# A change to a kernel

A Trainium2 kernel in raw Bass for eight cores. Each change is traced through the code before it is run; then its result is given, and at the end why.

## The inputs

From the reference program:

~~~python
kernel_name = 'mk_sandwich_d1_jaxref_2048_5f0d7f'
def setup_inputs(seed: int = 0):
    np.random.seed(seed)
    _w = jnp.asarray
    def _L0_attn_setup():
        import jax, jax.numpy as jnp
        import numpy as np
        import math
        D = 256
        N = 2048
        B = 8
        N_PLUS_1 = 2048
        key = jax.random.key(seed)
        k1, k2, k3, k4, k5 = jax.random.split(key, 5)
        scale = 1.0 / math.sqrt(D)
        return {'Z_in': jax.random.normal(k1, (B, D + 1, N), dtype=jnp.float32), 'A_l': jax.random.normal(k2, (D, D), dtype=jnp.float32) * scale, 'r_l': jax.random.normal(k3, (1,), dtype=jnp.float32), 'B_l': jax.random.normal(k4, (D, D), dtype=jnp.float32) * scale, 'C_l': jax.random.normal(k5, (D, D), dtype=jnp.float32) * scale}
    _L0_attn_in = _L0_attn_setup()
    def _L0_ffn_setup():
        import jax, jax.numpy as jnp
        import numpy as np
        HIDDEN = 2048
        INTER = 5632
        B, S = (2, 2048)
        def _ternary(key, shape):
            return jax.random.randint(key, shape, -1, 2).astype(jnp.float32)
        key = jax.random.key(seed)
        ks = jax.random.split(key, 7)
        x = jax.random.normal(ks[0], (B, S, HIDDEN), dtype=jnp.float32)
        gate_w = _ternary(ks[1], (INTER, HIDDEN))
        up_w = _ternary(ks[2], (INTER, HIDDEN))
        down_w = _ternary(ks[3], (HIDDEN, INTER))
        gate_s = jax.random.uniform(ks[4], (INTER,), minval=0.01, maxval=0.1, dtype=jnp.float32)
        up_s = jax.random.uniform(ks[5], (INTER,), minval=0.01, maxval=0.1, dtype=jnp.float32)
        down_s = jax.random.uniform(ks[6], (HIDDEN,), minval=0.01, maxval=0.1, dtype=jnp.float32)
        return {'x': x, 'gate_w': gate_w, 'up_w': up_w, 'down_w': down_w, 'gate_s': gate_s, 'up_s': up_s, 'down_s': down_s}
    _L0_ffn_in = _L0_ffn_setup()
    _d = {
        "L0_attn_Z_in": _L0_attn_in["Z_in"],
        "L0_attn_A_l": _L0_attn_in["A_l"],
        "L0_attn_r_l": _L0_attn_in["r_l"],
        "L0_attn_B_l": _L0_attn_in["B_l"],
        "L0_attn_C_l": _L0_attn_in["C_l"],
        "L0_ffn_gate_w": _L0_ffn_in["gate_w"],
        "L0_ffn_up_w": _L0_ffn_in["up_w"],
        "L0_ffn_down_w": _L0_ffn_in["down_w"],
        "L0_ffn_gate_s": _L0_ffn_in["gate_s"],
        "L0_ffn_up_s": _L0_ffn_in["up_s"],
        "L0_ffn_down_s": _L0_ffn_in["down_s"],
    }
    _x0 = _d["L0_attn_Z_in"]
    _d["L0_attn_Z_in"] = jax.random.normal(jax.random.fold_in(jax.random.key(seed), 1), (4, 2048, 2048), dtype=_x0.dtype)
    del _x0
    return _d
~~~

## The kernel

This version passes the check below. Parts that the changes do not touch are left out, as marked.

~~~python
from contextlib import ExitStack
import numpy as np
import ml_dtypes
import concourse.bass as bass
import concourse.mybir as mybir
from concourse.bass_utils import run_bass_kernel_spmd
F32 = mybir.dt.float32
BF16 = mybir.dt.bfloat16
AF = mybir.ActivationFunctionType
ALU = mybir.AluOpType
AX = mybir.AxisListType
P = 128
D = 2048
R = 1024
DT = R // P
NT = D // P
MQ = 512
NQ = D // MQ
J = 256
II = 5632
IT = II // P
HT = D // P
EPS = 1e-5
ORD = [2, 3, 0, 1, 4, 5, 6, 7]
BLKS = [6] * 6 + [8]
BASE = [sum(BLKS[:b]) for b in range(len(BLKS))]
NB = len(BLKS)
WS = 3
HS = 10
NM = IT
# ... lines 31 to 35 left out
PROD = {1: (A11, B11), 2: (A12, B21), 3: (S4, B22), 4: (A22, T4),
        5: (S1, T1), 6: (S2, T2), 7: (S3, T3)}
FULL, HEAD, REST = range(3)
COLS = (slice(0, MQ), slice(0, MQ - P), slice(MQ - P, MQ))
EARLY = 2
C_RL, C_MK, C_OM, C_LM, C_GS, C_US = 0, 1, 9, 17, 18, 62
C_N = 106
def build_nc():
    nc = bass.Bass("TRN2", target_bir_lowering=False,
                   dynamic_dma_scratch_size=4096)
    t_x = nc.dram_tensor("x", [R, D], F32, kind="ExternalInput")
    t_xf = nc.dram_tensor("xcol", [DT - 2, P, NT, P], F32, kind="ExternalInput")
    t_xtop = nc.dram_tensor("xtop", [J, D], F32, kind="ExternalInput")
    t_bc = nc.dram_tensor("bc", [P, 3, 2, J], F32, kind="ExternalInput")
    t_cpk = nc.dram_tensor("cpk", [P, C_N], F32, kind="ExternalInput")
    t_idm = nc.dram_tensor("idm", [P, 2, P], BF16, kind="ExternalInput")
    t_gu = nc.dram_tensor("gu", [NM, P, 4, R], F32, kind="ExternalInput")
    t_dw = nc.dram_tensor("dw", [2, IT, P, 2, MQ], F32, kind="ExternalInput")
    t_ds = nc.dram_tensor("dsr", [P, D], F32, kind="ExternalInput")
    t_y = nc.dram_tensor("y", [R, D], F32, kind="ExternalOutput")
    t_mu = nc.dram_tensor("mu", [DT - 2, P], F32, kind="Internal")
    t_c21 = nc.dram_tensor("c21", [4, P, R], F32, kind="Internal")
    es = ExitStack()
    glob = ExitStack()
    def sb(name, shape, dtype=F32, stack=glob):
        return stack.enter_context(nc.sbuf_tensor(name, shape, dtype))
# ... lines 62 to 100 left out
    def views(size, *groups):
        out = []
        for group in groups:
            with ExitStack() as s:
                out.append([sb(n, sh, dt, s) for n, sh, dt in group])
        sb(f"hold{nc.sbuf_base}", [P, size // 4])
        return out
    ((vp, lc, pc), (stg,), (hdn, tmp)) = views(
# ... lines 109 to 112 left out
        [("hdn", [P, HS, R], BF16), ("tmp", [P, 4, MQ], F32)])
    ((_, bcb, amixb, gT, Xn, V, mub, _, att),
     (bop, _, acch, stage, dT),
     (x1r, junk, _, accl), (_, dwm), (_, wx, tmpe, wse)) = views(
        122880,
        [("padA", [P, 32768 // 4], F32),
         ("bcb", [P, 2, 2, J], BF16), ("amixb", [P, 2, J], BF16),
         ("gT", [P, 2, J], BF16),
         ("Xn", [P, 2, D], BF16), ("V", [P, 2, D], BF16),
         ("mub", [P, 2, P], F32), ("padD", [P, 3072 // 4], F32), ("att", [P, NT, D], BF16)],
        [("bop", [P, 7, 8, MQ], BF16), ("padH", [P, 4, R], F32),
         ("acch", [P, 4, D], F32), ("stage", [P, 2, MQ], F32),
# ... lines 125 to 128 left out
        [("padK", [P, 73728 // 4], F32), ("wx", [P, 4, R], BF16),
         ("tmpe", [P, 7, MQ], F32), ("wse", [P, EARLY, R], BF16)])
    ((xf, xT, xr), (wr, ws, sg, dwr, dS), (_, dwl), (_, dsB)) = views(
        70656,
        [("xf", [P, 3, NT, P], F32), ("xT", [P, 3, NT, P], BF16),
         ("xr", [P, 4, D], F32)],
        [("wr", [P, WS, 4, R], BF16), ("ws", [P, 2, 2, R], BF16),
# ... lines 136 to 141 left out
    ps = psum.enter_context(nc.psum_tensor("ps", [P, 8, MQ], F32))
    GB = (6, 7)
    def t0_bank(k):
        return {5: 2, 6: 1}.get(k, k % 4)
    XT_D = (0, 1, 4, 5, 6, 7)
    def xc_by(i, nt=NT - 1):
        k = XT_D.index(i)
        return 4 * k + nt // 4 + 1
    def lt_by(i):
        return a_lt, 2 * i + 2
    def sem(name):
        return es.enter_context(nc.semaphore(name))
# ... lines 154 to 163 left out
    d_y = [sem(f"d_y{k}") for k in range(4)]
    d_xf = [sem(f"d_xf{s}") for s in range(3)]
    d_mo, d_mb = sem("d_mo"), sem("d_mb")
    p_lt, a_lt, v_xc = sem("p_lt"), sem("a_lt"), sem("v_xc")
    d_wx = sem("d_wx")
    p_g, p_v, p_s, p_xt, p_m = (sem(n) for n in (
        "p_g", "p_v", "p_s", "p_xt", "p_m"))
    p_p, p_d = sem("p_p"), sem("p_d")
    v_eps, v_idle, v_own, v_mv, v_g, v_nb, v_xn, v_v, v_att = (
# ... lines 173 to 189 left out
    ATT_A = [(0, 2, 3, 5, 7), (0, 2, 4, 6), (0, 2, 4, 6), (0, 2, 4, 6)]
    def att_by(n):
        on_a = sum(p in ATT_A[q] for q in range(4) for p in range(8)
                   if 8 * q + p <= n)
        if n % 8 in ATT_A[n // 8]:
            return a_att, on_a
        return v_att, n + 1 - on_a + (n == 31)
    def pair_bank(n):
        q, p = n // 8, n % 8
        return (4, 6, 0)[n % 3 if q < 2 else (p + 1) % 2]
    MIX = [(0, 0), (0, 1), (0, 2), (1, 0), (1, 1), (0, 3), (1, 2), (1, 3)]
    MIX += [(i, q) for i in range(2, DT) for q in range(NQ)]
    MIX_N = {t: k + 1 for k, t in enumerate(MIX)}
# ... lines 203 to 205 left out
    P_EARLY = [(2, 1, FULL), (2, 2, FULL), (0, 1, FULL), (1, 1, FULL),
# ... lines 207 to 210 left out
    P_N = {t: i + 1 for i, t in enumerate(P_EARLY)}
    def pn(m, k, c=FULL):
        if (m, k, c) in P_N:
            return P_N[m, k, c]
        n = len(P_EARLY)
        if k in (1, 2):
            return n + 7 * (m - 3) + {1: 4, 2: 6}[k]
        n += 7 * (m - 2)
        if m == NM - 1:
            return n + {6: 1, 5: 2, 7: 3, 4: 4, 3: 5}[k]
        return n + {6: 1, 5: 2, 7: 3, 4: 5, 3: 7}[k]
    C_EARLY = [(0, 1, FULL), (1, 1, FULL), (0, 6, HEAD), (1, 6, HEAD),
               (2, 1, FULL), (0, 7, HEAD), (1, 7, HEAD), (0, 6, REST),
               (1, 6, REST), (0, 7, REST), (1, 7, REST)]
    C_N_EARLY = {t: i + 1 for i, t in enumerate(C_EARLY)}
    def cn(m, k, c=FULL):
        if (m, k, c) in C_N_EARLY:
            return C_N_EARLY[m, k, c]
        return len(C_EARLY) + 3 * (m - 2) + {1: 0, 6: 1, 7: 2}[k]
    def tmp_of(m, k):
        if m < EARLY or (m, k) == (EARLY, 1):
            return tmpe[:, 3 * m + {1: 0, 6: 1, 7: 2}[k], :]
        return tmp[:, (3 * (m - 2) + {1: 0, 6: 1, 7: 2}[k] - 1) % 4, :]
    J_EARLY = [(0, 2, FULL), (1, 2, FULL), (0, 7, HEAD), (1, 7, HEAD),
               (0, 3, HEAD), (1, 3, HEAD), (0, 7, REST), (1, 7, REST),
               (0, 3, REST), (1, 3, REST), (2, 2, FULL)]
    J_N = {t: i + 1 for i, t in enumerate(J_EARLY)}
    def jn(m, k, c=FULL):
        if (m, k, c) in J_N:
            return J_N[m, k, c]
        n = len(J_EARLY)
        if k == 2:
            return n + 3 * (m - 3) + 2
        n += 3 * (m - 2)
        if m == NM - 1:
            return n + {7: 1, 3: 2}[k]
        return n + {7: 1, 3: 3}[k]
    H_EARLY = [(0, 0, FULL), (1, 1, HEAD), (1, 0, HEAD), (0, 1, HEAD),
               (1, 1, REST), (1, 0, REST), (0, 1, REST)]
    H_N = {t: i + 1 for i, t in enumerate(H_EARLY)}
    def hn(gi, h, c=REST):
        if gi < 2:
            return H_N[gi, h, FULL if (gi, h) == (0, 0) else c]
        return len(H_EARLY) + 4 * (gi // 2 - 1) + {
            (0, 0): 1, (1, 1): 2, (1, 0): 3, (0, 1): 4}[(gi % 2, h)]
    def wn(m, k):
        return 3 * m + k
    TS = (T1, T2, T3, T4)
    def tn(i, t):
        return 4 * (i - 4) + TS.index(t) + 1
    def banks_of(m):
        if m < EARLY:
            return m, 2 + m
        r = 2 * (m - 2)
        return (4, 6, 7)[r % 3], (4, 6, 7)[(r + 1) % 3]
    def bank_2(m):
        return (6, 7)[m] if m < EARLY else 5
    def w_by(m):
        if m == 3:
            return d_wx, 16
        return d_w[m % WS], 16 * (m // WS + (0 if m % WS == 0 and m > 3 else 1))
    def w_of(m):
        return wx[:, :, :] if m == 3 else wr[:, m % WS, :, :]
    LI_H = {2: (0, 0), 7: (1, 1), 4: (1, 0), 3: (0, 1)}
    LAST = DT - 1
    LB = NB - 1
    def blk_of(gi):
        return next(k for k in range(NB) if gi < BASE[k] + BLKS[k])
    def w_at(m, k):
        if k == S4 and m < EARLY:
            return wse[:, m, :]
        if k in (S1, S4):
            return ws[:, m % 2, 0, :]
        if k == S2:
            return ws[:, m % 2, 1, :]
        return w_of(m)[:, k, :]
    def dw_row(gi, hc):
        k = gi - BASE[LB]
        t = dwl[:, k] if k < 6 else dwm[:, k - 6]
        return t[:, hc % 2, hc // 2, :]
    def unit(m):
        b = blk_of(m)
        n = m - BASE[b]
        return None if b == 0 or n > 3 else 4 * (b - 1) + n
    STEPS = ((A11, B11), (A12, B21), (S2, T2), (S1, T1), (S3, T3), (S4, B22),
             (A22, T4))
    UNITS = 4 * LB
    STEP_V = {0: 1, 1: 2, 2: 3, 3: 4, 4: 5, 5: 6}
    def row(tt, lo=0, hi=D):
        if tt < 4:
            t = acch[:, tt, lo:hi]
        elif hi - lo == D:
            return accl[:, :, tt - 4, :]
        else:
            t = accl[:, lo // R, tt - 4, lo % R:lo % R + hi - lo]
        return halves(t) if hi - lo == D else t
    def halves(t):
        return t.rearrange("p (d c) -> p d c", d=2)
    def sync(e):
        def load_x(i):
            dt = ORD[i]
            e.dma_start(xr[:, i % 4, :],
                        t_x.ap()[dt * P:(dt + 1) * P, :]).then_inc(
                            d_xl[i % 4], 16)
        def store_x1(i):
            dt = ORD[i]
            e.wait_ge(v_x1, i + 1)
            e.dma_start(t_y.ap()[dt * P:(dt + 1) * P, :],
                        xr[:, i % 4, :]).then_inc(d_sp[i], 16)
        for k, (lo, hi) in enumerate([(0, R), (R, D)]):
            for jt in range(2):
                e.dma_start(xr[:, 2 + jt, lo:hi],
                            t_xtop.ap()[jt * P:(jt + 1) * P, lo:hi]).then_inc(
                                d_xt[jt][k], 16)
        e.wait_ge(d_xt[0][1], 16)
        load_x(0)
        e.dma_start(idm[:, :, :], t_idm.ap()).then_inc(d_idm, 16)
        e.dma_start(cpk[:, :], t_cpk.ap()).then_inc(d_cpk, 16)
        load_x(1)
        def load_xf(k):
            if k >= 3:
                e.wait_ge(v_xc, xc_by(XT_D[k - 3]))
            e.dma_start(xf[:, k % 3, :, :], t_xf.ap()[k]).then_inc(
                d_xf[k % 3], 16)
        def mean(i):
            k = XT_D.index(i)
            dt = ORD[i]
            e.wait_ge(v_nmu, i + 1)
            e.dma_start(t_mu.ap()[k].unsqueeze(1),
                        nmu1[:, dt:dt + 1]).then_inc(d_mo, 16)
            if k >= 2:
                e.wait_ge(v_xc, xc_by(XT_D[k - 2]))
            e.wait_ge(d_mo, 16 * (k + 1))
            e.dma_start(mub[:, k % 2, :],
                        t_mu.ap()[k].partition_broadcast(P)).then_inc(d_mb, 16)
        load_xf(0)
        e.dma_start(stg[:, 2, :, :], t_bc.ap()[:, 2]).then_inc(d_amx, 16)
        load_xf(1)
        mean(0)
        e.wait_ge(v_xn, 4)
        load_x(2)
        mean(1)
        e.wait_ge(a_xn, 4)
        load_x(3)
        load_xf(2)
        load_xf(3)
        load_xf(4)
        for p in range(DT):
            if 4 <= p + 2 < DT:
                mean(p + 2)
            if 4 <= p + 3 < DT:
                e.wait_ge(d_sp[p - 1], 16)
                e.wait_ge(a_lnf, p)
                load_x(p + 3)
            if p == 3:
                load_xf(5)
            store_x1(p)
        e.wait_ge(p_p, pn(NM - 3, 3))
        e.dma_start(dsB[:, :], t_ds.ap()).then_inc(d_ds, 16)
        e.wait_ge(p_p, pn(NM - 1, 3))
        e.wait_ge(d_sp[6], 16)
        e.dma_start(x1r[:, 0, :], t_y.ap()[6 * P:7 * P, :]).then_inc(d_xo6, 16)
        e.wait_ge(d_c, 16 * UNITS)
        e.dma_start(accl[:, 0, :, :],
                    t_c21.ap().rearrange("t p c -> p t c")).then_inc(d_cl, 16)
        e.wait_ge(d_sp[7], 16)
        e.dma_start(x1r[:, 1, :], t_y.ap()[7 * P:8 * P, :]).then_inc(d_xo7, 16)
        for k in range(2):
            e.wait_ge(v_st6, k + 1)
            e.dma_start(t_y.ap()[6 * P:7 * P, k * R:(k + 1) * R],
                        row(6, k * R, (k + 1) * R)).then_inc(d_y[k], 16)
        for k in range(4):
            ks = slice(k * MQ, (k + 1) * MQ)
            e.wait_ge(v_st7, k + 1)
            e.dma_start(t_y.ap()[7 * P:8 * P, ks],
                        row(7, k * MQ, (k + 1) * MQ)).then_inc(d_y[k], 16)
        e.wait_ge(d_ya, 96)
        for k in range(4):
            e.wait_ge(d_y[k], 32 if k < 2 else 16)
    def gpsimd(e):
        def load_w(m):
            e.dma_start(w_of(m), t_gu.ap()[m]).then_inc(w_by(m)[0], 16)
        def next_w(m):
            e.wait_ge(v_w4, m + 1)
            e.wait_ge(p_p, pn(m, 4, REST if m < EARLY else FULL))
            load_w(m + 3)
        def load_dw(b, j, p):
            gi = BASE[b] + 2 * p
            e.dma_start(
                dwr[:, j, 2 * p:2 * p + 2, :, :],
                t_dw.ap()[j, gi:gi + 2].rearrange(
                    "t p d c -> p t d c")).then_inc(d_dw[j], 16)
        def load_row(k):
            dst = dwl[:, k] if k < 6 else dwm[:, k - 6]
            e.dma_start(dst, t_dw.ap()[:, BASE[LB] + k].rearrange(
                "j p d c -> p j d c")).then_inc(d_dl[k // 6], 16)
        e.wait_ge(d_xt[0][0], 16)
        e.dma_start(bcb[:, :, :, :], t_bc.ap()[:, 0:2]).then_inc(d_bc, 16)
        for m in range(3):
            e.wait_ge(v_xc, xc_by(m + 5))
            load_w(m)
        e.wait_ge(p_m, MIX_N[(LAST, 3)])
        load_w(3)
        next_w(1)
        e.wait_ge(d_sp[5], 16)
        e.wait_ge(a_lnf, 6)
        load_dw(0, 0, 0)
        load_dw(0, 0, 1)
        for m in range(2, NM):
            b = blk_of(m)
            n = m - BASE[b]
            u = unit(m)
            if b:
                if n < 2:
                    if u == 0:
                        e.wait_ge(d_sp[6], 16)
                        e.wait_ge(a_lnf, 7)
                    if n == 0:
                        load_dw(b - 1, 1, 0)
                        load_dw(b - 1, 1, 1)
                    else:
                        load_dw(b - 1, 1, 2)
                elif b < LB and n < 4:
                    e.wait_ge(p_d, 7 * (4 * b - 2))
                    if n == 2:
                        load_dw(b, 0, 0)
                        load_dw(b, 0, 1)
                    else:
                        load_dw(b, 0, 2)
                elif b == LB and n < 7:
                    e.wait_ge(p_d, 7 * (4 * b - 2) if n < 4 else 28 * b)
                    for k in {2: (0,), 3: (1,), 4: (), 5: (2, 3, 4),
                              6: (5, 6, 7)}[n]:
                        load_row(k)
            if m + 3 < NM:
                next_w(m)
            if m == 2:
                load_dw(0, 0, 2)
            if u is not None:
                e.wait_ge(a_st, u + 1)
                dst = t_c21.ap()[2 * (n % 2):2 * (n % 2) + 2, :,
                                 (n // 2) * MQ:(n // 2 + 1) * MQ].rearrange(
                                     "t p c -> p t c")
                if b == 1:
                    e.dma_start(dst, stage[:, :, :]).then_inc(d_c, 16)
                else:
                    e.dma_start(dst, stage[:, :, :],
                                accum_op=ALU.add).then_inc(d_c, 16)
        for tt in range(6):
            e.wait_ge(a_nrm, tt + 1)
            e.wait_ge(d_sp[ORD.index(tt)], 16)
            e.dma_start(halves(t_y.ap()[tt * P:(tt + 1) * P, :]), row(tt),
                        accum_op=ALU.add).then_inc(d_ya, 16)
    def tensor(e):
        def idle(n):
            for _ in range(n):
                e.matmul(ps[:, 3, :], att[:, NT - 1, 0:P],
                         att[:, NT - 1, 0:MQ], start=True, stop=True)
        def v_mm(q, banks):
            if q == 0:
                e.wait_ge(v_g, 2)
                e.wait_ge(v_xn, 1)
                e.wait_ge(a_xn, 1)
            elif q == 1:
                e.wait_ge(v_xn, 4)
                e.wait_ge(a_xn, 4)
            else:
                e.wait_ge(a_v, q)
                e.wait_ge(v_v, q)
            for jt in range(2):
                for kt in range(2):
                    t = e.matmul(
                        ps[:, banks[jt], :], gT[:, kt, jt * P:(jt + 1) * P],
                        Xn[:, kt, q * MQ:(q + 1) * MQ],
                        start=(kt == 0), stop=(kt == 1))
                t.then_inc(p_v, 1)
        def score_mm(q, nt):
            n = 8 * q + nt // 2
            bk = pair_bank(n) + nt % 2
            if nt == 0:
                e.wait_ge(a_v, q + 1)
                e.wait_ge(v_v, q + 1)
            if q == 0 and nt % 4 == 0:
                e.wait_ge(v_xn, nt // 4 + 1)
                e.wait_ge(a_xn, nt // 4 + 1)
            if nt % 2 == 0:
# ... lines 497 to 506 left out
        def t0_mm(i, q, nt):
            k = MIX_N[(i, q)] - 1
            if nt == 0:
                if i not in XT_D:
                    e.wait_ge(a_xt, i - 1)
                    e.wait_ge(v_xt, i - 1)
# ... lines 513 to 519 left out
                else:
                    e.wait_ge(*att_by(14))
            if i in XT_D and q == 0 and nt % 4 == 0:
                e.wait_ge(v_xc, xc_by(i, nt))
            if i == 0 and nt % 2 == 0:
                e.wait_ge(*att_by(8 * q + nt // 2))
            t = e.matmul(
                ps[:, t0_bank(k), :], xT[:, i % 3, nt, :],
                att[:, nt, q * MQ:(q + 1) * MQ],
                start=(nt == 0), stop=(nt == NT - 1))
            if nt == NT - 1:
                t.then_inc(p_m, 1)
        def t0(i, q):
            for nt in range(NT):
                t0_mm(i, q, nt)
# ... lines 535 to 636 left out
        def down_step(u, k):
# ... lines 638 to 666 left out
            for z in range(2):
                lo = (2 * tp + z) * P
                for p in range(3):
                    even, odd = (BASE[b] + 2 * p) % HS, (BASE[b] + 2 * p + 1) % HS
# ... lines 671 to 674 left out
                    else:
                        lhs = dS[:, (S1, S2, S4).index(ka), p, :]
                    if kb in (B11, B12):
                        rhs = dwr[:, j, 2 * p, kb // B12, :]
                    elif kb in (B21, B22):
                        rhs = dwr[:, j, 2 * p + 1, kb // B22, :]
                    else:
                        rhs = dT[:, (T1, T2, T4).index(kb), p, :]
                    at = lo + (MQ if ka in (A21, A22) else 0)
                    t = e.matmul(
                        ps[:, 2 * (k % 2) + z, :], lhs[:, at:at + P], rhs,
# ... lines 686 to 688 left out
        def down_mm(tt, gi, hc, bk):
            return e.matmul(
                ps[:, bk, :], hdn[:, gi % HS, tt * P:(tt + 1) * P],
                dw_row(gi, hc),
                start=(gi == BASE[LB]), stop=(gi == IT - 1))
        def down_needs(gi, tt):
            e.wait_ge(v_h, hn(gi, tt // 4))
            if tt == 0 and gi == BASE[LB]:
                e.wait_ge(d_dl[0], 96)
            if tt == 0 and gi == IT - 2:
                e.wait_ge(d_dl[1], 32)
# ... lines 700 to 715 left out
        for nt in range(NT):
            score_mm(1, nt)
            if nt == 11:
                v_mm(2, (2, 3))
        def spread(i, q, lo, nt):
            if nt < lo:
                return
            at = -(-(nt - lo) * NT // (NT - lo))
            to = -(-(nt + 1 - lo) * NT // (NT - lo))
            for k in range(at, to):
                t0_mm(i, q, k)
# ... lines 727 to 802 left out
            for hc in range(4):
                t = down_mm(0, gi, hc, hc)
        t.then_inc(p_d, 1)
        for tt in range(1, DT):
            for hc in range(4):
                bk = 4 * (tt % 2) + hc
                if tt == 1:
                    e.wait_ge(*((v_j, jn(NM - 2, 3)), (v_j, jn(NM - 1, 2)),
                                (v_h, hn(IT - 1, 0)),
                                (v_j, jn(NM - 1, 3)))[hc])
                elif tt == 2:
                    e.wait_ge(v_a, 6 * UNITS + 1)
                else:
                    e.wait_ge(v_p, 2 * (tt - 3) + hc // 2 + 1)
                for gi in range(BASE[LB], IT):
                    if tt == 4 and hc == 0:
                        down_needs(gi, tt)
                    t = down_mm(tt, gi, hc, bk)
                t.then_inc(p_d, 1)
    def vector(e):
        own = [0]
        def mine(ins):
            own[0] += 1
            ins.then_inc(v_own, 1)
        def settle():
            e.wait_ge(v_own, own[0])
        def chunk(i, c):
            if c == 0:
                e.wait_ge(d_xl[i % 4], 16 * (i // 4 + 1))
                if i > 0:
                    e.wait_ge(v_nmu, i)
            e.bn_stats(bn6[:, c, :],
                       xr[:, i % 4, c * MQ:(c + 1) * MQ]).then_inc(v_st, 1)
        def ends(i):
            dt = ORD[i]
            e.wait_ge(v_st, 4 * i + 4)
            mine(e.bn_aggr(mv1[:, dt, :],
                           bn6[:, :, :].rearrange("p a b -> p (a b)")))
            settle()
            e.tensor_scalar_mul(nmu1[:, dt:dt + 1], mv1[:, dt, 0:1],
                                -1.0).then_inc(v_nmu, 1)
            mine(e.tensor_scalar(e1[:, dt:dt + 1], mv1[:, dt, 1:2], EPS, EPS,
                                 ALU.add, ALU.mult))
            rl = cpk[:, C_RL:C_RL + 1]
            if dt < 2:
                if i == 2:
                    e.wait_ge(d_cpk, 16)
                e.wait_ge(a_sd, i - 1)
                mine(e.tensor_tensor(
                    sS[:, dt:dt + 1], sd1[:, dt:dt + 1],
                    cpk[:, C_OM + dt:C_OM + dt + 1], ALU.mult))
                settle()
                e.scalar_tensor_tensor(
                    sS[:, dt:dt + 1], cpk[:, C_MK + dt:C_MK + dt + 1], rl,
                    sS[:, dt:dt + 1], ALU.mult, ALU.add).then_inc(v_ss, 1)
            else:
                if i == 0:
                    e.wait_ge(d_cpk, 16)
                e.tensor_tensor(
                    sS[:, dt:dt + 1], cpk[:, C_MK + dt:C_MK + dt + 1], rl,
                    ALU.mult).then_inc(v_ss, 1)
        def v_out(q, banks):
            e.wait_ge(p_v, 2 * q + 2)
            e.tensor_copy(V[:, 1, q * MQ:(q + 1) * MQ],
                          ps[:, banks[1], :]).then_inc(v_v, 1)
        def att_out(n):
            q, p = n // 8, n % 8
            if p in ATT_A[q]:
                return
            bk = pair_bank(n)
            e.wait_ge(p_s, n + 1)
            e.tensor_scalar_max(
                att[:, 2 * p:2 * p + 2, q * MQ:(q + 1) * MQ],
                ps[:, bk:bk + 2, :], 0.0).then_inc(v_att, 1)
            if n == 31:
                e.wait_ge(v_att, att_by(n)[1] - 1)
                e.tensor_scalar(att[:, NT - 1, D - 1:D], att[:, NT - 1, D - 1:D],
                                cpk[:, C_LM:C_LM + 1], None,
                                ALU.mult).then_inc(v_att, 1)
        def xt_out(i):
            e.wait_ge(p_xt, 2 * i - 2)
            src = ps[:, 6:8, :].rearrange("p b c -> p (b c)")
            e.tensor_copy(xT[:, i % 3, 8:16, :],
                          src.rearrange("p (k c) -> p k c", c=P)).then_inc(
                              v_xt, 1)
        def center(i, quarters=(0, 1, 2, 3)):
            k = XT_D.index(i)
            e.wait_ge(d_mb, 16 * (k + 1))
            e.wait_ge(d_xf[k % 3], 16 * (k // 3 + 1))
            if i >= 3:
                e.wait_ge(p_m, MIX_N[(i - 3, 3)])
            lo, n = 4 * quarters[0], len(quarters)
            e.tensor_tensor(
                xT[:, i % 3, lo:lo + 4 * n, :],
                xf[:, k % 3, lo:lo + 4 * n, :],
                mub[:, k % 2, :].unsqueeze(1).broadcast_to([P, 4 * n, P]),
                ALU.add).then_inc(v_xc, n)
        def epi(i, q):
            dt, k = ORD[i], MIX_N[(i, q)]
            qs = slice(q * MQ, (q + 1) * MQ)
            e.wait_ge(p_m, k)
            if q == 0:
                e.wait_ge(v_ss, i + 1)
                if i == 0:
                    e.wait_ge(a_amx, 1)
                if i > 1:
                    e.wait_ge(v_x1, i - 1)
            e.scalar_tensor_tensor(
                vp[:, i % 2, qs], ps[:, t0_bank(k - 1), :], sS[:, dt:dt + 1],
                xr[:, i % 4, qs], ALU.mult, ALU.add,
                accum_out=nacc[:, dt, q:q + 1]).then_inc(v_epi, 1)
        def norm_a_sum(i):
            dt = ORD[i]
            c = slice(dt, dt + 1)
            e.wait_ge(v_epi, MIX_N[(i, 3)])
            mine(e.reduce_sum(m1s[:, c], nacc[:, dt, :], AX.X))
            settle()
            mine(e.scalar_tensor_tensor(
                va[:, c], m1s[:, c], -1.0 / (D * D), m1s[:, c],
                ALU.mult, ALU.mult))
        def norm_a_var(i):
            dt = ORD[i]
            c = slice(dt, dt + 1)
            e.wait_ge(a_sq1, SQ1_N[(i, 1)])
            mine(e.reduce_sum(q1s[:, c], sq1[:, dt, :], AX.X))
            settle()
            e.scalar_tensor_tensor(
                va[:, c], q1s[:, c], 1.0 / D, va[:, c],
                ALU.mult, ALU.add).then_inc(v_va, 1)
        def x1(i):
            dt = ORD[i]
            c = slice(dt, dt + 1)
            e.wait_ge(a_rn, i + 1)
            e.scalar_tensor_tensor(
                xr[:, i % 4, :], vp[:, i % 2, :], rN[:, c], xr[:, i % 4, :],
                ALU.mult, ALU.add, accum_out=s2a[:, c]).then_inc(v_x1, 1)
        def norm_b_var(i):
            dt = ORD[i]
            c = slice(dt, dt + 1)
            e.wait_ge(v_x1, i + 1)
            mine(e.scalar_tensor_tensor(
                vb[:, c], s2a[:, c], -1.0 / (D * D), s2a[:, c],
                ALU.mult, ALU.mult))
            mine(e.scalar_tensor_tensor(
                cN[:, c], m1s[:, c], -1.0 / D, rN[:, c], ALU.mult, ALU.mult))
            e.wait_ge(v_own, own[0] - 1)
            e.wait_ge(a_sq2, i + 1)
            e.scalar_tensor_tensor(
                vb[:, c], q2a[:, c], 1.0 / D, vb[:, c],
                ALU.mult, ALU.add).then_inc(v_vb, 1)
        def norm_b_bias(i):
            dt = ORD[i]
            c = slice(dt, dt + 1)
            e.wait_ge(a_r2, i + 1)
            e.scalar_tensor_tensor(
                ng2[:, c], s2a[:, c], -1.0 / D, r2[:, c],
                ALU.mult, ALU.mult).then_inc(v_ng, 1)
        def t_sum(i, t):
            o = (ORD[i] % 4) * P
            in0, in1 = {T1: (B12, B11), T2: (B22, T1), T3: (B22, B12),
                        T4: (B21, T2)}[t]
            if t == T1:
                e.wait_ge(*lt_by(i))
            elif t == T2:
                e.wait_ge(v_ts, tn(i, T1))
            elif t == T4:
                e.wait_ge(v_ts, tn(i, T2))
            e.tensor_tensor(
                bop[:, t, :, o:o + P], bop[:, in0, :, o:o + P],
                bop[:, in1, :, o:o + P], ALU.subtract).then_inc(v_ts, 1)
        def gated(gi, h, q, src, cols=FULL):
            if gi < HS:
                e.wait_ge(v_x1, min(7 + gi // 4, 8))
            else:
                e.wait_ge(p_d, 28 * (blk_of(gi - HS) + 1))
            e.wait_ge(a_s, hn(gi, h, cols))
            at = COLS[cols]
            e.scalar_tensor_tensor(
                hdn[:, gi % HS, h * MQ + at.start:h * MQ + at.stop], src,
                cpk[:, C_US + gi:C_US + gi + 1], sg[:, q, at],
                ALU.mult, ALU.mult).then_inc(v_h, 1)
        def w_sum(m, k):
            out, in0, in1, op = (
                (S1, A21, A22, ALU.add), (S2, S1, A11, ALU.subtract),
                (S3, A11, A21, ALU.subtract), (S4, A12, S2, ALU.subtract))[k]
            if k == 0:
# ... lines 989 to 1001 left out
        def join(m, k, cols=FULL):
            a_bk, b_bk = banks_of(m)
            at = COLS[cols]
            src = {2: 1, 7: 7, 3: 6}[k]
            bk = bank_2(m) if k == 2 else b_bk
            e.wait_ge(p_p, pn(m, 5 if k == 7 else k, cols))
            e.wait_ge(a_c, cn(m, src, cols))
            e.tensor_tensor(tmp_of(m, src)[:, at], tmp_of(m, src)[:, at],
                            ps[:, bk, at], ALU.add).then_inc(v_j, 1)
        def gated_join(m, k, cols=FULL):
            if m % 2:
                li, h = LI_H[k]
                at = COLS[cols]
                e.wait_ge(v_j, jn(m, k, cols))
                gated(2 * (m // 2) + li, h, 2 * li + h,
                      tmp_of(m, {2: 1, 7: 7, 3: 6}[k])[:, at], cols)
        def gated_last(m, cols=FULL):
            e.wait_ge(p_p, pn(m, 4, cols))
            gated(2 * (m // 2) + 1, 0, 2,
                  ps[:, banks_of(m)[0], COLS[cols]], cols)
# ... lines 1022 to 1036 left out
                (b12, b22, b12), (dT[:, 2, :, :], b21, dT[:, 1, :, :]))[k]
            e.tensor_tensor(out, in0, in1, ALU.subtract).then_inc(v_dt, 1)
        def hd_sums(b, p):
            even, odd = (BASE[b] + 2 * p) % HS, (BASE[b] + 2 * p + 1) % HS
            a11, a21 = hdn[:, even, 0:MQ], hdn[:, even, MQ:R]
            a12, a22 = hdn[:, odd, 0:MQ], hdn[:, odd, MQ:R]
            if p == 0:
                if b == 0:
                    e.wait_ge(d_sp[7], 16)
                    e.wait_ge(a_lnf, 8)
                else:
                    e.wait_ge(p_d, 28 * b)
            e.wait_ge(v_h, hn(BASE[b] + 2 * p + 1, 1))
            e.wait_ge(v_h, hn(BASE[b] + 2 * p, 1))
            n = 4 * (3 * b + p)
            e.tensor_tensor(dS[:, 0, p, :], a21, a22, ALU.add).then_inc(v_ds, 1)
            e.wait_ge(v_ds, n + 1)
            e.tensor_tensor(dS[:, 1, p, :], dS[:, 0, p, :], a11,
                            ALU.subtract).then_inc(v_ds, 1)
            e.wait_ge(v_ds, n + 2)
            e.tensor_tensor(dS[:, 2, p, :], a12, dS[:, 1, p, :],
                            ALU.subtract).then_inc(v_ds, 1)
            e.tensor_tensor(a21, a11, a21, ALU.subtract).then_inc(v_ds, 1)
        def down_out(u, k):
            b, j, tp = u // 4, u % 4 // 2, u % 2
            o = j * MQ
            two = slice(2 * tp, 2 * tp + 2)
            dst = (acch[:, two, o:o + MQ], acch[:, two, R + o:R + o + MQ],
                   acc22[:, two, o:o + MQ])[(Q11, Q11, Q12, Q22, Q22, Q12)[k]]
            src = ps[:, 2 * (k % 2):2 * (k % 2) + 2, :]
            e.wait_ge(p_d, 7 * u + k + 1)
            if b == 0 and k in (0, 2, 3):
                e.tensor_copy(dst, src).then_inc(v_a, 1)
            else:
                if k == 0:
                    e.wait_ge(v_a, 6 * u)
                elif k in (1, 4, 5):
                    e.wait_ge(v_a, 6 * u + {1: 1, 4: 4, 5: 3}[k])
                e.tensor_tensor(dst, dst, src, ALU.add).then_inc(v_a, 1)
        e.memset(eps_c[:, :], EPS).then_inc(v_eps, 1)
        e.memset(att[:, NT - 1, 0:MQ], 0.0).then_inc(v_idle, 1)
        for k in range(2):
            for jt in range(2):
                e.wait_ge(d_xt[jt][k], 16)
                for c in (2 * k, 2 * k + 1):
                    mine(e.bn_stats(bnx[:, jt, c, :],
                                    xr[:, 2 + jt, c * MQ:(c + 1) * MQ]))
        settle()
        for jt in range(2):
            e.bn_aggr(mvx[:, jt, :],
                      bnx[:, jt, :, :].rearrange("p a b -> p (a b)")).then_inc(
                          v_mv, 1)
        for kt in range(2):
            e.wait_ge(p_g, kt + 1)
            e.tensor_copy(gT[:, kt, :], ps[:, GB[kt], 0:J]).then_inc(v_g, 1)
        e.wait_ge(a_rx, 1)
        e.wait_ge(v_mv, 2)
        e.scalar_tensor_tensor(nbx[:, :], mvx[:, 1, 0:1], -1.0, rx[:, 1:2],
                               ALU.mult, ALU.mult).then_inc(v_nb, 1)
        for q in range(NQ):
            qs = slice(q * MQ, (q + 1) * MQ)
            e.tensor_scalar(Xn[:, 0, qs], xr[:, 2, qs], mvx[:, 0, 0:1],
                            rx[:, 0:1], ALU.subtract, ALU.mult).then_inc(
                                v_xn, 1)
        v_out(0, (0, 1))
        chunk(0, 0)
        chunk(0, 1)
        for p in range(8):
            att_out(p)
            if p == 1:
                chunk(0, 2)
            elif p == 3:
                chunk(0, 3)
            elif p == 5:
                v_out(1, (2, 3))
            elif p == 6:
                ends(0)
        for p in range(8):
            att_out(8 + p)
            if p < 4:
                chunk(1, p)
            elif p == 4:
                ends(1)
            elif p == 5:
                v_out(2, (2, 3))
            elif p == 6:
                center(0, (0,))
            else:
                center(0, (1,))
        for p in range(8):
            att_out(16 + p)
            if p == 0:
                center(0, (2,))
                center(0, (3,))
            elif p < 4:
                center(1, (p - 1,))
            elif p == 4:
                v_out(3, (2, 3))
                center(1, (3,))
            elif p == 5:
                chunk(2, 0)
            elif p == 6:
                chunk(2, 1)
        for p in range(8):
            att_out(24 + p)
            if p == 0:
                epi(0, 0)
            elif p == 1:
                chunk(2, 2)
            elif p == 2:
                epi(0, 1)
            elif p == 3:
                chunk(2, 3)
                ends(2)
            elif p == 4:
                chunk(3, 0)
            elif p == 5:
                chunk(3, 1)
            elif p == 6:
                chunk(3, 2)
            else:
                chunk(3, 3)
                ends(3)
        epi(0, 2)
        xt_out(2)
        epi(1, 0)
        epi(1, 1)
        epi(0, 3)
        norm_a_sum(0)
        norm_a_var(0)
        x1(0)
        epi(1, 2)
        norm_b_var(0)
        norm_b_bias(0)
        epi(1, 3)
        for i in range(2, DT):
            p = i - 1
            ahead = i + 2 < DT
            norm_a_sum(p)
            norm_a_var(p)
            x1(p)
            epi(i, 0)
            if ahead and i > 2:
                chunk(i + 2, 0)
            epi(i, 1)
            if i == 2:
                xt_out(3)
            if 4 <= i + 1 < DT:
                center(i + 1)
            if 4 <= i - 2:
                for t in TS:
                    t_sum(i - 2, t)
            if ahead and i > 2:
                chunk(i + 2, 1)
            norm_b_var(p)
            norm_b_bias(p)
            epi(i, 2)
            if ahead:
                for c in range(2 if i > 2 else 0, 4):
                    chunk(i + 2, c)
                ends(i + 2)
            epi(i, 3)
        norm_a_sum(LAST)
        for k in range(3):
            w_sum(0, k)
        norm_a_var(LAST)
        x1(LAST)
        for t in (T1, T2, T3):
            t_sum(6, t)
        norm_b_var(LAST)
        w_sum(1, 0)
        norm_b_bias(LAST)
        w_sum(1, 1)
        t_sum(6, T4)
        w_sum(1, 2)
        join(0, 2)
        w_sum(0, 3)
        w_sum(1, 3)
        join(1, 2)
        gated_join(1, 2)
        join(0, 7, HEAD)
        t_sum(LAST, T1)
        t_sum(LAST, T2)
        join(1, 7, HEAD)
        gated_join(1, 7, HEAD)
        t_sum(LAST, T3)
        t_sum(LAST, T4)
        join(0, 3, HEAD)
        gated_last(1, HEAD)
        join(1, 3, HEAD)
        gated_join(1, 3, HEAD)
        w_sum(2, 0)
        w_sum(2, 1)
        join(0, 7, REST)
        join(1, 7, REST)
        join(0, 3, REST)
        join(1, 3, REST)
        gated_join(1, 7, REST)
        gated_last(1, REST)
        gated_join(1, 3, REST)
        join(2, 2)
        w_sum(2, 2)
        for m in range(2, NM):
            b, u = blk_of(m), unit(m)
            n = m - BASE[b]
            more = m + 1 < NM
            if n == 0:
                hd_sums(b - 1, 2)
            if more:
                w_sum(m + 1, 0)
            if u is not None:
                down_out(u, 0)
            if more:
                w_sum(m + 1, 1)
            if u is not None:
                down_out(u, 1)
            if n == 2 and b:
                dw_sums(b - 1, 1, 3)
            join(m, 7)
            gated_join(m, 7)
            w_sum(m, 3)
            if b < LB and n == 5:
                hd_sums(b, 0)
            if u is not None:
                down_out(u, 2)
                down_out(u, 3)
            if more:
                if m % 2:
                    gated_last(m)
                w_sum(m + 1, 2)
                if u is not None:
                    down_out(u, 4)
                join(m + 1, 2)
                gated_join(m + 1, 2)
# ... lines 1271 to 1284 left out
        gated_join(NM - 1, 3)
        def add(tt, lo, hi):
            at = row(tt, lo, hi).rearrange("p (a b) -> p a b", b=MQ)
            e.wait_ge(p_d, 7 * UNITS + 1 + 4 * (tt - 1) + hi // MQ)
            bk = 4 * (tt % 2)
            e.tensor_tensor(at, at, ps[:, bk + lo // MQ:bk + hi // MQ, :],
                            ALU.add).then_inc(v_p, 1)
        def scale(tt, lo, hi):
            at = row(tt, lo, hi)
            n = hi // R if tt < LAST else hi // MQ
            k = n - 1
            e.wait_ge(v_p, 2 * (tt - 1) + n)
            e.scalar_tensor_tensor(
                at, at, 1.0, dsB[:, lo:hi], ALU.mult,
                ALU.mult, accum_out=wpart[:, tt % 2, k:k + 1]).then_inc(v_sc, 1)
        def means(tt):
            c = slice(tt, tt + 1)
            mine(e.tensor_scalar_mul(nmW[:, c], wsum[:, c], -1.0 / D))
            mine(e.scalar_tensor_tensor(
                vw[:, c], wsum[:, c], -1.0 / (D * D), wsum[:, c],
                ALU.mult, ALU.mult))
        def joined(tt):
            n = 4 if tt == LAST else 2
            e.wait_ge(v_sc, 1 + 2 * (tt - 1) + n)
            mine(e.reduce_sum(wsum[:, tt:tt + 1], wpart[:, tt % 2, 0:n], AX.X))
            settle()
            means(tt)
        def variance(tt):
            c = slice(tt, tt + 1)
            settle()
            e.scalar_tensor_tensor(
                vw[:, c], wsq[:, c], 1.0 / D, vw[:, c],
                ALU.mult, ALU.add).then_inc(v_vw, 1)
        def bias(tt):
            c = slice(tt, tt + 1)
            e.wait_ge(a_rw, tt + 1)
            e.scalar_tensor_tensor(
                bW[:, c], nmW[:, c], rW[:, c], cN[:, c],
                ALU.mult, ALU.add).then_inc(v_bw, 1)
        def sum_x1(tt, lo, hi):
            return e.tensor_tensor(
                row(tt, lo, hi), row(tt, lo, hi), x1r[:, tt - 6, lo:hi],
                ALU.add)
        first = acch[:, 0, :].rearrange("p (a b) -> p a b", b=MQ)
        e.wait_ge(p_d, 7 * UNITS + 1)
        e.wait_ge(v_a, 6 * UNITS)
        e.tensor_tensor(first, first, ps[:, 0:4, :], ALU.add).then_inc(v_a, 1)
        e.wait_ge(d_ds, 16)
        e.wait_ge(v_a, 6 * UNITS + 1)
# ... lines 1334 to 1338 left out
        for tt in range(1, LAST):
            if tt == 4:
                e.wait_ge(d_cl, 16)
            add(tt, 0, R)
            scale(tt, 0, R)
            e.wait_ge(a_sqw, tt)
            variance(tt - 1)
            add(tt, R, D)
            bias(tt - 1)
            scale(tt, R, D)
            joined(tt)
        for k in range(2):
            add(LAST, k * MQ, (k + 1) * MQ)
            scale(LAST, k * MQ, (k + 1) * MQ)
        e.wait_ge(a_sqw, 7)
        variance(6)
        add(LAST, R, R + MQ)
        scale(LAST, R, R + MQ)
        bias(6)
        add(LAST, R + MQ, D)
        scale(LAST, R + MQ, D)
        joined(LAST)
# ... lines 1361 to 1374 left out
    def scalar(e):
        own = [0]
        def mine(ins):
            own[0] += 1
            ins.then_inc(a_own, 1)
        def settle():
            e.wait_ge(a_own, own[0])
        def v_out(q, banks):
            e.wait_ge(p_v, 2 * q + 1)
            e.copy(V[:, 0, q * MQ:(q + 1) * MQ],
                   ps[:, banks[0], :]).then_inc(a_v, 1)
        def att_out(n):
            q, p = n // 8, n % 8
            if p not in ATT_A[q]:
                return
            bk = pair_bank(n)
            e.wait_ge(p_s, n + 1)
            e.activation(att[:, 2 * p:2 * p + 2, q * MQ:(q + 1) * MQ],
                         ps[:, bk:bk + 2, :], AF.Relu).then_inc(a_att, 1)
        def cast(i, half):
            dt = ORD[i]
            hs = slice(half * R, (half + 1) * R)
            if half == 0:
                e.wait_ge(v_nmu, i + 1)
                if i == 3:
                    e.wait_ge(p_xt, 2)
            e.activation(pc[:, hs], xr[:, i % 4, hs], AF.Identity,
                         bias=nmu1[:, dt:dt + 1]).then_inc(a_cast, 1)
        def sd(i):
            c = slice(ORD[i], ORD[i] + 1)
            e.wait_ge(v_nmu, i + 1)
            mine(e.activation(lnt1[:, c], mv1[:, ORD[i], 1:2], AF.Ln,
                              bias=eps_c[:, :]))
            settle()
            e.activation(sd1[:, c], lnt1[:, c], AF.Exp,
                         scale=0.5).then_inc(a_sd, 1)
        def xt_out(i):
            e.wait_ge(p_xt, 2 * i - 3)
            src = ps[:, 4:6, :].rearrange("p b c -> p (b c)")
            e.copy(xT[:, i % 3, 0:8, :],
                   src.rearrange("p (k c) -> p k c", c=P)).then_inc(a_xt, 1)
        def lt_out(i, g):
            b = 2 if (i, g) == (6, 0) else 6 if i == LAST else 4 + 2 * g
            dt = ORD[i]
            o = (dt % 4) * P
            c = 2 * (dt // 4) + g
            e.wait_ge(p_lt, 2 * i + g + 1)
            e.copy(bop[:, c, :, o:o + P],
                   ps[:, b:b + 2, :].rearrange(
                       "p b (k c) -> p (b k) c", c=P)).then_inc(a_lt, 1)
        def square1(i, half):
            dt = ORD[i]
            hs = slice(half * R, (half + 1) * R)
            e.wait_ge(v_epi, MIX_N[(i, 2 * half + 1)])
            if i >= 2:
                e.wait_ge(p_lt, 2 * i - 2)
            e.activation(lc[:, i % 2, hs], vp[:, i % 2, hs], AF.Square,
                         accum_out=sq1[:, dt, half:half + 1]).then_inc(
                             a_sq1, 1)
        def norm_a(i):
            c = slice(ORD[i], ORD[i] + 1)
            e.wait_ge(v_va, i + 1)
            mine(e.activation(lnA[:, c], va[:, c], AF.Ln, bias=e1[:, c]))
            settle()
            e.activation(rN[:, c], lnA[:, c], AF.Exp,
                         scale=-0.5).then_inc(a_rn, 1)
        def square2(i):
            c = slice(ORD[i], ORD[i] + 1)
            e.wait_ge(v_x1, i + 1)
            e.wait_ge(a_sq1, SQ1_N[(i, 1)])
            e.activation(lc[:, i % 2, :], xr[:, i % 4, :], AF.Square,
                         accum_out=q2a[:, c]).then_inc(a_sq2, 1)
        def norm_b(i):
            c = slice(ORD[i], ORD[i] + 1)
            e.wait_ge(v_vb, i + 1)
            mine(e.activation(lnB[:, c], vb[:, c], AF.Ln, bias=eps_c[:, :]))
            settle()
            e.activation(r2[:, c], lnB[:, c], AF.Exp,
                         scale=-0.5).then_inc(a_r2, 1)
            e.wait_ge(v_ng, i + 1)
            e.activation(lc[:, i % 2, :], xr[:, i % 4, :], AF.Identity,
                         scale=r2[:, c], bias=ng2[:, c]).then_inc(a_lnf, 1)
        def silu(gi, h, q, src, cols=FULL):
            if gi >= 2:
                e.wait_ge(v_h, hn(gi - 2, h))
            e.activation(sg[:, q, COLS[cols]], src, AF.Silu,
                         scale=cpk[:, C_GS + gi:C_GS + gi + 1]).then_inc(a_s, 1)
        def take(m, k, cols=FULL):
            at = COLS[cols]
            e.wait_ge(p_p, pn(m, k, cols))
            if cn(m, k) > len(C_EARLY) + 4:
                n = 3 * (m - 2) + {1: 0, 6: 1, 7: 2}[k] - 4
                m0, k0 = 2 + n // 3, (2, 3, 7)[n % 3]
                li, h = LI_H[k0]
                gi = 2 * (m0 // 2) + li
                e.wait_ge(v_h if m0 % 2 else a_s, hn(gi, h))
            e.copy(tmp_of(m, k)[:, at],
                   ps[:, banks_of(m)[0], at]).then_inc(a_c, 1)
        def joined(m, k, cols=FULL):
            if m % 2 == 0:
                li, h = LI_H[k]
                e.wait_ge(v_j, jn(m, k, cols))
                silu(2 * (m // 2) + li, h, 2 * li + h,
                     tmp_of(m, {2: 1, 7: 7, 3: 6}[k])[:, COLS[cols]], cols)
        def silu_last(m, cols=FULL):
            e.wait_ge(p_p, pn(m, 4, cols))
            silu(2 * (m // 2) + 1, 0, 2,
                 ps[:, banks_of(m)[0], COLS[cols]], cols)
# ... lines 1483 to 1587 left out
        def squares(tt, k):
            ks = slice(0, D) if k is None else slice(k * MQ, (k + 1) * MQ)
            s = wsq[:, tt:tt + 1] if k is None else qpart[:, tt % 2, k:k + 1]
            e.wait_ge(v_sc, 1 + 2 * tt if k is None else 2 * tt + k)
            if tt:
                e.wait_ge(a_sqw, tt + (k or 0))
            e.activation(halves(junk[:, :]) if k is None else junk[:, ks],
                         row(tt, ks.start, ks.stop), AF.Square,
                         accum_out=s).then_inc(a_sqw, 1)
        def rstd(tt):
            c = slice(tt, tt + 1)
            e.wait_ge(v_vw, tt + 1)
            mine(e.activation(lnW[:, c], vw[:, c], AF.Ln, bias=eps_c[:, :]))
            settle()
            e.activation(rW[:, c], lnW[:, c], AF.Exp,
                         scale=-0.5).then_inc(a_rw, 1)
        def normed(tt, k):
            c = slice(tt, tt + 1)
            ks = slice(0, D) if k is None else slice(k * MQ, (k + 1) * MQ)
            e.wait_ge(v_bw, tt + 1)
            e.activation(row(tt, ks.start, ks.stop),
                         row(tt, ks.start, ks.stop), AF.Identity,
                         scale=rW[:, c], bias=bW[:, c]).then_inc(a_nrm, 1)
# ... lines 1611 to 1615 left out
        def normed_half(k):
            c = slice(6, 7)
            at = row(6, k * R, (k + 1) * R)
            e.wait_ge(v_bw, 7)
            e.activation(at, at, AF.Identity, scale=rW[:, c],
                         bias=bW[:, c]).then_inc(a_nrm, 1)
# ... lines 1622 to 1641 left out
def kernel(L0_attn_Z_in, L0_attn_A_l, L0_attn_r_l, L0_attn_B_l, L0_attn_C_l,
# ... lines 1643 to 1645 left out
    Z = np.asarray(L0_attn_Z_in, dtype=f32)
# ... lines 1647 to 1656 left out
    def pack_w(w):
        return w.T.reshape(HT, P, IT, P).transpose(2, 1, 0, 3).reshape(
            IT, P, D)
    def two(m):
        return m.reshape(2, P, J).transpose(1, 0, 2)
# ... lines 1662 to 1665 left out
    dw = np.ascontiguousarray(
        down_w.T.reshape(IT, P, 2, 2, MQ).transpose(3, 0, 1, 2, 4))
    ds = np.ascontiguousarray(np.broadcast_to(down_s.reshape(1, D), (P, D)))
    eye = np.eye(P, dtype=f32)
    nc = build_nc()
# ... lines 1671 to 1704 left out
~~~

## The check

Each version is built for the chip and then run in the instruction-level simulator with its race detector on. The run must end, and the outputs must be finite and agree with the reference within bounds. A version can fail by a data race, a semaphore race, a deadlock, NaN or inf, wrong values, a read of memory that it has not written, or a refusal by the build. The simulator fills memory that was never written with NaN and refuses most reads of bytes that still belong to an earlier tile.

## Change 1, to the kernel above

~~~diff
--- before.py
+++ after.py
@@ -388,6 +388,18 @@
         for k in range(4):
             e.wait_ge(d_y[k], 32 if k < 2 else 16)
     def gpsimd(e):
+        def center(i, quarters=(0, 1, 2, 3)):
+            k = XT_D.index(i)
+            e.wait_ge(d_mb, 16 * (k + 1))
+            e.wait_ge(d_xf[k % 3], 16 * (k // 3 + 1))
+            if i >= 3:
+                e.wait_ge(p_m, MIX_N[(i - 3, 3)])
+            lo, n = 4 * quarters[0], len(quarters)
+            e.tensor_tensor(
+                xT[:, i % 3, lo:lo + 4 * n, :],
+                xf[:, k % 3, lo:lo + 4 * n, :],
+                mub[:, k % 2, :].unsqueeze(1).broadcast_to([P, 4 * n, P]),
+                ALU.add).then_inc(v_xc, n)
         def load_w(m):
             e.dma_start(w_of(m), t_gu.ap()[m]).then_inc(w_by(m)[0], 16)
         def next_w(m):
@@ -406,9 +418,10 @@
                 "j p d c -> p j d c")).then_inc(d_dl[k // 6], 16)
         e.wait_ge(d_xt[0][0], 16)
         e.dma_start(bcb[:, :, :, :], t_bc.ap()[:, 0:2]).then_inc(d_bc, 16)
-        for m in range(3):
-            e.wait_ge(v_xc, xc_by(m + 5))
-            load_w(m)
+        for i in XT_D:
+            center(i)
+            if i >= 5:
+                load_w(i - 5)
         e.wait_ge(p_m, MIX_N[(LAST, 3)])
         load_w(3)
         next_w(1)
@@ -885,18 +898,6 @@
             e.tensor_copy(xT[:, i % 3, 8:16, :],
                           src.rearrange("p (k c) -> p k c", c=P)).then_inc(
                               v_xt, 1)
-        def center(i, quarters=(0, 1, 2, 3)):
-            k = XT_D.index(i)
-            e.wait_ge(d_mb, 16 * (k + 1))
-            e.wait_ge(d_xf[k % 3], 16 * (k // 3 + 1))
-            if i >= 3:
-                e.wait_ge(p_m, MIX_N[(i - 3, 3)])
-            lo, n = 4 * quarters[0], len(quarters)
-            e.tensor_tensor(
-                xT[:, i % 3, lo:lo + 4 * n, :],
-                xf[:, k % 3, lo:lo + 4 * n, :],
-                mub[:, k % 2, :].unsqueeze(1).broadcast_to([P, 4 * n, P]),
-                ALU.add).then_inc(v_xc, n)
         def epi(i, q):
             dt, k = ORD[i], MIX_N[(i, q)]
             qs = slice(q * MQ, (q + 1) * MQ)
@@ -1119,20 +1120,10 @@
                 ends(1)
             elif p == 5:
                 v_out(2, (2, 3))
-            elif p == 6:
-                center(0, (0,))
-            else:
-                center(0, (1,))
         for p in range(8):
             att_out(16 + p)
-            if p == 0:
-                center(0, (2,))
-                center(0, (3,))
-            elif p < 4:
-                center(1, (p - 1,))
-            elif p == 4:
+            if p == 4:
                 v_out(3, (2, 3))
-                center(1, (3,))
             elif p == 5:
                 chunk(2, 0)
             elif p == 6:
@@ -1181,8 +1172,6 @@
             epi(i, 1)
             if i == 2:
                 xt_out(3)
-            if 4 <= i + 1 < DT:
-                center(i + 1)
             if 4 <= i - 2:
                 for t in TS:
                     t_sum(i - 2, t)
~~~

### Trace

1. Hunks in the diff's order.
- `gpsimd` gains `center`. It reads `xf` and `mub`, writes `xT`, waits on `d_mb`, `d_xf`, `p_m`, and increments `v_xc` by `n`.
- The `for m in range(3)` loop with `e.wait_ge(v_xc, xc_by(m + 5))` and `load_w(m)` becomes a loop over `XT_D` that calls `center(i)` and then `load_w(i - 5)` for i = 5, 6, 7.
- `vector` loses the definition of `center`.
- `vector` loses the quarter calls for i = 0 and 1, and `v_out(3)` stays at p == 4.
- `vector` loses `center(i + 1)` in the main loop.

2. Is the operand set legal on the new engine? `e.tensor_tensor(xT..., xf..., mub..., ALU.add)` takes two F32 SBUF inputs and gives a BF16 SBUF output, with no PSUM operand. The Trainium skill's GPSIMD page ("GPSIMD Engine Reference") bars that engine from PSUM, and it describes the two-input elementwise add. The shapes are [P,16,P] for all three, with `mub` broadcast. No illegal operand shows here.

3. `v_xc` counts. The six calls run with n = 4, so the values are 4, 8, 12, 16, 20, 24 for i = 0, 1, 4, 5, 6, 7. `xc_by(i, nt)` gives 4k + nt//4 + 1, so the PE thresholds for i = 0 are 1 to 4 and for i = 7 are 21 to 24. Each is met by its own center. One engine makes every printed increment. The thresholds hold.

4. Can the new order deadlock?
- `center(0)` needs `d_mb` 16. `mean(0)` waits `v_nmu` 1, which comes from `ends(0)` on the Vector queue, and that needs no center.
- `center(1)` needs `d_mb` 32. `mean(1)` follows `v_xn` 4 and `load_x(2)`, and waits `v_nmu` 2.
- `load_xf(3)` waits `v_xc` 4 and `load_xf(4)` waits 8. Both are met by those two centers.
- `center(4)` needs `d_mb` 48, from `mean(4)` at p = 2. That needs `v_nmu` 5, hence `ends(4)` in the Vector loop at i = 2, which sits ahead of every use of tile 4. It also needs `p_m` at `MIX_N[(1,3)]`.
- `center(5)` needs `d_xf[0]` at 32, from `load_xf(3)`, and `p_m` for (2,3).
- `load_xf(5)` at p = 3 waits `v_xc` 12, from `center(4)`. `center(7)` uses that load and `p_m` for (4,3).

No weight load is needed before these tiles, so the dependencies run forward.

5. Do the `xT` slots stay safe? Tiles 0 and 1 use slots 0 and 1; tile 4 uses slot 1 after (1,3); tile 5 uses slot 2 after (2,3); tile 6 uses slot 0 after (3,3); tile 7 uses slot 1 after (4,3). `xt_out(3)` on Vector writes slot 0, formerly after `center(0)` in the same queue. Before it, Vector runs `epi(0, 3)`, whose `p_m` wait follows PE products that themselves waited on `v_xc`. The cross-engine order survives.

6. `mub` overlaps `bop`. Offset of `mub`: 32768 + 2048 + 1024 + 1024 + 8192 + 8192 = 53248, within `bop` slot 6 (49152 to 57344). `t_sum(4)` writes columns 0 to 127 of each 1024-byte row, touching 53248 to 53504, the first half of `mub` slot 0. Could this precede `center(6)`, now on another engine? `t_sum(4)` runs at Vector loop i = 6, after `epi(6, 0)`. That waits `p_m` for (6,0), and `t0_mm(6, 0, nt)` waits `xc_by(6, nt)`. `center(6)` has therefore finished. `t_sum(5)` touches the other half of slot 0 and comes later. `t_sum(6)` touches slot 1 only after all `epi(7, q)`, which likewise follow `center(7)`. This suspicion closes on `e.wait_ge(v_xc, xc_by(i, nt))`.

7. `xf` against its new neighbour. `xf` is [P,3,16,128] F32: 3 slots of 8192 bytes at the start of the 70656-byte view. `wr` is [P,3,4,1024] BF16: again 3 slots of 8192 bytes from the same base. `wr` slot m is exactly `xf` slot m.
- i = 5: k = 3, `center(5)` reads `xf` slot 0; the next instruction, `load_w(0)`, writes `wr` slot 0.
- i = 6: k = 4, `center(6)` reads slot 1; `load_w(1)` writes slot 1.
- i = 7: k = 5, `center(7)` reads slot 2; `load_w(2)` writes slot 2.

Each load overwrites the very bytes that the instruction just in front reads.

8. What orders that pair? Before the change, `e.wait_ge(v_xc, xc_by(m + 5))` held the load until the read had finished: 16, 20, 24. That wait is gone. `load_w` is only `e.dma_start(w_of(m), ...).then_inc(...)`, with no wait inside, and `center` waits only before its add. Does queue order suffice? The GPSIMD page says that completion of a Pool instruction gates what waits on its semaphore and does not hold back the next Pool instruction, and that the eight cores start the next one separately. The Trainium skill's DMA page ("DMA: Bandwidth & Descriptors") has cores 0 and 1 building the descriptors while 16 SDMA engines move the bytes to all partitions. Neither page says that cores 2 to 7 have finished streaming `xf` when weights land. DMA latency would make an actual overwrite depend on timing: the add covers 2048 two-input elements, about 4.5 µs for that size, against about 1 µs to first byte. The overlap is therefore realistic, not a corner case.

9. Might another wait cover it by chance? Between `center(5)` and `load_w(0)` nothing stands. `center(6)` waits `p_m` for (3,3), but that follows `load_w(0)`. The PE's wait on `v_xc` for tile 5 does not gate the gpsimd queue. The finding stands for all three pairs.

10. Remaining removals. `bn6` reuse is gated by `v_nmu`, and `mub` refills by `v_xc` in `mean`. `ws` and `sg` overlay `xT` (24576 onward), and `w_sum(0, 0)` comes after `norm_a_sum(LAST)`, which waits `v_epi` for (7,3) and so for all readers. Parts of `t0_mm`, `w_sum` and `xt_tr` are left out and do not bear on step 8.

11. Weighing: counts, slots, deadlock and operand legality hold. The one fault is the unordered read of `xf` slot 0 by `center(5)` against the write of `wr` slot 0 by `load_w(0)`, repeated for slots 1 and 2. A race detector that does not count queue order as completion should report it at the first pair. The doubt is whether the detector treats an engine's earlier compute as finished when the same engine issues a DMA. The forecast is a data race.

Verdict before the run: it fails with a data race (chance of passing: 32 in 100).

### Result

The version failed with a data race.

~~~text
RaceCondition: Single-core race (core 0)
WRITE(wr) without proper synchronization with prior op READ(xf) which is Pool instruction #9, but this WRITE is only synchronized with Pool instructions through #7. The current op is SDMA packets on SWDGE queue 0 (qPoolDynamic) engines 0,1,2,3,4,5,6,7,8,9,10,11,12,13,14,15 (#1 on engine 0).
Prior Instruction I-168 :  PL TensorTensor out=[dt.bfloat16@xT_set+4096:[[6144, 128], [1, 2048]]] in=[dt.float32@xf_set:[[6144, 128], [1, 2048]], dt.float32@mub_set+128:[[256, 128], [0, 16], [1, 128]]] op=AluOpType.add  update:S[v_xc]+=4
Current Instruction I-169 :  PL DMACopy out=[dt.bfloat16@wr_set:[[12288, 128], [1, 4096]]] in=[dt.float32@gu_set:[[4096, 128], [1, 4096]]] queue=qPoolDynamic mode=Copy oob_is_err=True cce_op=AluOpType.bypass single_packet=False ant_dge_precooked=False  update:S[d_w0]+=16
~~~

## Trying a fix

Steps 7 to 9 found this fault. In core 0's message, the READ(xf) is Pool instruction #9, I-168, which is `center(5)`. I-169, the WRITE(wr), is `load_w(0)`, synchronized only through #7. The wait on `v_xc` that the changed loop dropped must return.

~~~diff
--- before.py
+++ after.py
@@ -422,4 +422,5 @@
             center(i)
             if i >= 5:
+                e.wait_ge(v_xc, xc_by(i))
                 load_w(i - 5)
         e.wait_ge(p_m, MIX_N[(LAST, 3)])
~~~

The wait asks for 16, 20 and 24 before the loads into `wr` slots 0, 1 and 2. Those are the totals after `center(5)`, `center(6)` and `center(7)`, each issued just ahead on the same queue, so no wait can block on later work. The adds stay on Pool. No buffer or semaphore is added. What remains open is a second race over `xT` or `mub` that the first report hid, possibly through left-out lines; the printed waits order both. Chance of passing: 90 in 100.

The patched version passed the check.

The run confirms that waiting for `v_xc` at 16, 20 and 24 orders the three loads behind their adds, and it shows no second fault; the patched version was not run on a chip. The patch cures the fault and keeps all six `center` calls on Pool. Each weight load, and what follows it on the Pool queue, now starts only after the add in front of it has completed. No other printed place needs the same mend.

## Why change 1 failed

The Trainium skill's page "GPSIMD Engine Reference" gives the deciding rule: completion of a Pool instruction gates what waits on its semaphore, and program order does not hold back the next Pool instruction. Before the change, `e.wait_ge(v_xc, xc_by(m + 5))` in front of `load_w(m)` protected the reads.

Whether a chip is exposed too was not run.

The trace in hindsight. The forecast was right. Step 7 and step 8's point about queue order decided it and hold.

Step 8's comparison of 4.5 µs with 1 µs, ending "realistic, not a corner case", was a guess. Step 6 assumed that `t_sum` writes `bop` slot 6; the lines fixing that index are left out.

The result settles step 11's doubt: the detector does not take queue order behind a Pool add as completion for a DMA.

To carry over. When compute moves onto the Pool queue that also issues DMAs, and an old cross-engine wait is dropped as redundant, check whether any later DMA on that queue overwrites bytes that the compute reads or writes, or reads bytes that it writes, under any name that shares the memory. If so, something must still order the DMA after the compute's completion, such as a wait on the compute's own semaphore, a wait on work that itself waited for it, or an explicit drain.
